# A change to a kernel

A Trainium2 kernel in raw Bass. Each change is traced through the code before it is run; then its result is given, and at the end why.

## The inputs

From the reference program:

~~~python
kernel_name = 'mk_gnn_preln_d2_gnn_r8_59b4fa'
~~~

The reference program's inputs, by name, type and shape:

~~~text
x: float32 [6250, 128]
src: int32 [106250]
dst: int32 [106250]
edge_type_16: int32 [106250]
L0_gnn_W1: float32 [128, 128]
L0_gnn_b1: float32 [128]
L0_gnn_W2: float32 [128, 128]
L0_gnn_b2: float32 [128]
L1_gnn_edge_emb_W: float32 [16, 32]
L1_gnn_msg_W: float32 [128, 160]
L1_gnn_msg_b: float32 [128]
L1_gnn_upd_W: float32 [128, 128]
L1_gnn_upd_b: float32 [128]
L1_gnn_ln_g: float32 [128]
L1_gnn_ln_b: float32 [128]
~~~

## The kernel

This version passes the check below. Parts that the changes do not touch are left out, as marked.

~~~python
import concourse.bass as bass
from concourse import mybir
from contextlib import ExitStack
from collections import namedtuple
P = 128
C = 8
GE = C * P
GROUPS_STEP = 4
STEPS_MAIN = 13
BLOCK_C = GROUPS_STEP * C
GROUPS = 2 * STEPS_MAIN * GROUPS_STEP
Early = namedtuple("Early", "start v blocks groups first")
def gnn_program(nc, N, x, src, dst, first_dst, etype_cols, etype, W1T, b1, W2T, b2, embT, msgWT, msg_b,
# ... lines 14 to 21 left out
    F = x.shape[1]
    TILES = x.shape[0] // P
# ... lines 24 to 26 left out
    LAYERS = 3
    B = STEPS_MAIN
    NB = (B + 4, B + 4, B)
    OFF = (0, NB[0], NB[0] + NB[1])
    SORTED = max(NB)
    EXTRA = SORTED - B
    FIRST = tuple(n * GROUPS_STEP for n in NB)
    NG = tuple(GROUPS - f for f in FIRST)
    GOFF = (0, NG[0], NG[0] + NG[1])
# ... lines 36 to 42 left out
        at = sum(map(len, UNITS))
        UNITS.append(range(at, at + (7 if len(UNITS) < 4 else 6)))
    U, J = len(UNITS), 7
    assert sum(map(len, UNITS)) == BUCKETS and U % 2 == 0
    assert BLOCK_C == 32 and TILES == 49
    assert N + WIN_G <= COLS and N - 1 + WIN_B <= COLS
# ... lines 49 to 52 left out
    assert WIN_B == DIGIT * DIGIT
# ... lines 54 to 60 left out
        at = sum(map(len, PAIR_UNITS))
        PAIR_UNITS.append(range(at, at + (4 if len(PAIR_UNITS) < 4 else 3)))
    PAIR = 2 * U
    PAIRED = NB[1] // 2 * PAIR
    assert PAIR_UNITS[-1][0] >= TILES - 1 and PAIR_UNITS[-1][-1] - SPILL + 1 >= PAIR_UNITS[-1][0]
    assert len(PAIR_UNITS) == PAIR and sum(map(len, PAIR_UNITS)) == BUCKETS
    NEAR_HALVES = ((0, 4), (4, 3))
    ctx = ExitStack()
    with ctx:
# ... lines 70 to 80 left out
        near_tab = nc.dram_tensor("near_tab", (NB[0], P, BUCKETS, WIN_B), bf16, kind="Internal").ap()
# ... lines 82 to 152 left out
        htab = sb("htab", [P, TILES, K3 * F], bf16)
# ... lines 154 to 213 left out
        earlier = take([P, BC, TP], fp16, 2)
# ... lines 215 to 237 left out
        banks = ctx.enter_context(nc.psum_tensor("banks", [P, 8, 512], fp32))
# ... lines 239 to 253 left out
        y_ps = [banks[:, 2 + k, :].rearrange("p (t f) -> p t f", f=F) for k in range(2)]
# ... lines 255 to 284 left out
        group_added = sem("group_added")
# ... lines 286 to 335 left out
        y_made = sem("y_made")
        y_read = sem("y_read")
# ... lines 338 to 342 left out
        first_part = sem("first_part")
        rest_made = sem("rest_made")
        second_part = sem("second_part")
# ... lines 346 to 370 left out
        NV = len(UNITS_POST)
# ... lines 372 to 396 left out
        class Count:
            def __init__(self, eng, layer, b, first):
                self.K = b + OFF[layer]
# ... lines 400 to 402 left out
            def unit(self, u, last_step=False, since=0):
                return self(U, u + 1 - (U if last_step else 0) - OFF[since] * U)
            def before(self, times=1):
                return self(times, 0)
        def tiles_of(v):
            i, h = UNITS_POST[v]
            return range(i * STEP + HALVES[h][0], i * STEP + sum(HALVES[h]))
        def in_unit(v):
            return slice(tiles_of(v)[0], tiles_of(v)[-1] + 1)
# ... lines 412 to 416 left out
        part = lambda k: slice(k * F, (k + 1) * F)
        GROUP_HOT = (0, 2, 4, 6)
        def place(layer, k):
            return (k + 1) * NB[layer] * U // NG[layer] - 1
        PLACES = [[place(layer, k) for k in range(NG[layer])] for layer in range(LAYERS)]
        def group_at(layer, at):
            return PLACES[layer].index(at) if at in PLACES[layer] else None
        class Group:
            def __init__(self, layer, k):
                self.k, self.n, self.g = k, GOFF[layer] + k, FIRST[layer] + k
# ... lines 427 to 434 left out
        def added_with(b):
            return min(2 * (b // 2 + 1), NB[1])
        def early_units(layer):
            half = node_of(FIRST[layer])
            ready = []
            for v in range(NV):
                begin, end = tiles_of(v)[0] * P, (tiles_of(v)[-1] + 1) * P + MARGIN
                if end <= half:
                    blocks = [b for b in range(NB[layer]) if node_of(b * GROUPS_STEP) >= end]
                    ready += [((added_with(b - 1) if layer == 1 else b) * U + 1, v, b, 0) for b in blocks[:1]]
                elif begin >= half + MARGIN:
                    groups = [k for k in range(NG[layer]) if node_of(FIRST[layer] + k) >= end]
                    ready += [(PLACES[layer][k - 1] + 2, v, 0, k) for k in groups[:1]]
            units = []
            for start, v, b, k in sorted(ready):
                if layer == 1:
                    start, first = max([start] + [e.start + APART for e in units[-1:]]), None
                    if start + later(12) >= NB[layer] * U:
                        continue
                else:
                    free = max([0] + [e.first + 2 for e in units[-1:]])
                    first = [at >= start for at in PLACES[layer][free:]].index(True) + free
                    if first + 1 >= NG[layer]:
                        continue
                    start = PLACES[layer][first + 1]
                    if start + 6 >= NB[layer] * U:
                        continue
                units.append(Early(start, v, b, k, first))
            return units
        EARLY = (None, early_units(1), early_units(2))
# ... lines 465 to 470 stand in the diff
            for i, e in enumerate(EARLY[2]):
                if k - e.first in (0, 1):
                    return i, k - e.first
            return None
        def halves_before(k):
            return sum(2 if k > e.first + 1 else 1 if k > e.first else 0 for e in EARLY[2])
        def half_tiles(i, half):
            t = tiles_of(EARLY[2][i].v)
            return t[0:2] if half == 0 else t[2:]
        def at_least(layer):
            low = [0] * GROUPS
            for e in EARLY[layer]:
                end = (tiles_of(e.v)[-1] + 1) * P
                for b in range(NB[layer]):
                    if e.groups == 0 and b >= e.blocks:
                        low[b * GROUPS_STEP] = max(low[b * GROUPS_STEP], end)
                for k in range(NG[layer]):
                    if k >= e.groups:
                        low[FIRST[layer] + k] = max(low[FIRST[layer] + k], end)
            return low
# ... lines 491 to 499 left out
        r_of = lambda i: r_e[i % 2] if i < NE[1] else r_t[i - NE[1]]
        o_of = lambda i: o_e[i % 2] if i < NE[1] else o_t[i - NE[1]]
        LAST = tuple(n * U for n in NB)
# ... lines 503 to 507 left out
        def near_stores(k):
            return 16 * len(range(k, NB[0] * U, NEAR_SLOTS))
        AGAIN = (0, 21, 12)
        AGAIN_AT = (0, 0, AGAIN[1] * NE[1])
        ADD_AT = [min([k for k in range(NG[2]) if PLACES[2][k] >= e.start + 9] + [NG[2] - 1]) for e in EARLY[2]]
        LOAD_AT = [max(PLACES[2][e.first] - 4, EARLY[2][i - 3].start + 13 if i >= 3 else 0) for i, e in enumerate(EARLY[2])]
        assert all(at <= PLACES[2][e.first] for at, e in zip(LOAD_AT, EARLY[2]))
        @block.sync
        def _(sp):
# ... lines 517 to 541 left out
            def store_first(i):
                for h in range(2):
                    sp.wait_ge(parts_ready[h], i + 1)
                    sp.dma_start(tab_v[0][:, tiles(i, h), :], htab[:, tiles(i, h), :]).then_inc(stored[h], 16)
            def store_tables(layer):
                for v in range(NV):
                    h = UNITS_POST[v][1]
                    sp.wait_ge(parts_ready[h], layer * STEPS + v // 2 + 1)
                    sp.dma_start(tab_v[layer][:, in_unit(v), :], htab[:, in_unit(v), :]).then_inc(stored[h], 16)
            def store_h2(i):
                v = ORDER[1][i]
# ... lines 553 to 557 left out
                sp.dma_start(h2_tab[:, in_unit(v), :], rows_[:, 0:len(tiles_of(v)), :]).then_inc(h2_stored[i % 2], 16)
            def store_y(i):
                v = ORDER[1][i]
                sp.wait_ge(y_read, i + 1)
                sp.dma_start(tab_v[2][:, in_unit(v), :], o_of(i)[:, 0:len(tiles_of(v)), :]).then_inc(y_stored[i % 2], 16)
            def store_parts(i):
                v = ORDER[1][i]
                sp.wait_ge(third_part, i + 1)
                sp.dma_start(parts_tab[:, in_unit(v), :], parts_e[i % 2][:, 0:len(tiles_of(v)), :]).then_inc(parts_stored[i % 2], 16)
# ... lines 567 to 573 left out
            def load_h2(i):
                v = ORDER[2][i]
                if i >= 3:
                    sp.wait_ge(out_stored[i % 3], 16 * (i // 3))
                sp.dma_start(z_e[i % 3][:, 0:len(tiles_of(v)), :], h2_tab[:, in_unit(v), :]).then_inc(h2_loaded[i % 3], 16)
            def store_out(i):
                v = ORDER[2][i]
                sp.wait_ge(out_ready, i + 1)
                sp.dma_start(out_v[:, in_unit(v), :], z_e[i % 3][:, 0:len(tiles_of(v)), :]).then_inc(out_stored[i % 3], 16)
# ... lines 583 to 600 left out
            def load_near(n):
                if n >= NB[1] * U:
                    return
                if n >= RING:
                    sp.wait_ge(unit_summed, OFF[1] * U + n - RING + 1)
# ... lines 606 to 613 left out
            for layer in range(LAYERS):
# ... lines 615 to 638 left out
                unrolled(NB[layer], step)
# ... lines 640 to 655 left out
                if layer == 1:
                    for at in range(LAST[1], LAST[1] + later(16) + 1):
                        early_stores(at)
                    sp.wait_ge(far_known, 1)
                    with sp.If(sp.value_load(flag[0:1, 0:1], min_val=0, max_val=P) > 0):
# ... lines 661 to 665 left out
                        for i, e in enumerate(EARLY[1]):
# ... lines 667 to 669 left out
                            sp.dma_start(xres[:, in_unit(e.v), :], x_v[:, in_unit(e.v), :]).then_inc(again_in, 16)
                            sp.wait_ge(again, AGAIN[1] * (i + 1))
                            sp.dma_start(h2_tab[:, in_unit(e.v), :], h2_e[0][:, 0:n, :]).then_inc(again_stored, 16)
                            sp.dma_start(tab_v[2][:, in_unit(e.v), :], o_e[0][:, 0:n, :]).then_inc(again_stored, 16)
                            sp.dma_start(parts_tab[:, in_unit(e.v), :], parts_e[0][:, 0:n, :]).then_inc(again_stored, 16)
# ... lines 675 to 677 left out
                    sp.wait_ge(unit_summed, U * (OFF[1] + NB[1]))
                    sp.wait_ge(sums_ready, 2)
                    for e in EARLY[1]:
                        sp.dma_start(htab[:, in_unit(e.v), :], parts_tab[:, in_unit(e.v), :]).then_inc(parts_loaded, 16)
# ... lines 682 to 688 left out
            for at in range(LAST[2], LAST[2] + 13):
# ... lines 690 to 692 left out
            with sp.If(sp.value_load(flag[0:1, 0:1], min_val=0, max_val=P) > 0):
                sp.wait_ge(block_added, OFF[2] + NB[2])
# ... lines 695 to 703 left out
                for i, e in enumerate(EARLY[2]):
                    n = len(tiles_of(e.v))
                    sp.dma_start(own[:, 0:n, :], h2_tab[:, in_unit(e.v), :]).then_inc(again_in, 16)
                    sp.wait_ge(again, AGAIN_AT[2] + AGAIN[2] * (i + 1))
                    sp.dma_start(out_v[:, in_unit(e.v), :], own[:, 0:n, :]).then_inc(again_stored, 16)
# ... lines 709 to 717 left out
        def _(pool):
# ... lines 719 to 740 left out
            nc.gpsimd.affine_select(out=digit_mask[:, :, :], in_=digit_mask[:, :, :], compare_op=ALU.not_equal, fill=1.0,
                                    base=0, pattern=[[-1, DIGIT], [0, DIGIT]], channel_multiplier=1).then_inc(consts, 1)
            nc.gpsimd.affine_select(out=ident[:, :], in_=ident[:, :], compare_op=ALU.not_equal, fill=1.0,
                                    base=0, pattern=[[-1, P]], channel_multiplier=1).then_inc(consts, 1)
            nc.gpsimd.affine_select(out=below[:, :], in_=below[:, :], compare_op=ALU.is_gt, fill=0.0,
                                    base=0, pattern=[[1, P]], channel_multiplier=-1).then_inc(consts, 1)
            def second_of_unit(v):
                pool.wait_ge(rest_made, v + 1)
                nc.gpsimd.tensor_copy(htab[:, in_unit(v), part(1)], r_u[v % SLOTS][:, 0:len(tiles_of(v)), :])\
                    .then_inc(second_part, 1)
            def clear_sums(layer):
                for i, v in enumerate(ORDER[1] if layer == 1 else range(NV)):
                    own = tiles_of(v)
                    if layer == 0 and i >= 3:
                        second_of_unit(i - 3)
                    if layer == 1:
                        pool.wait_ge(sums_ready, 2)
                    pool.wait_ge(products_done, layer * NV + i + 1)
                    nc.gpsimd.memset(agg[:, own[0] * P:(own[-1] + 1) * P], 0.0).then_inc(sums_cleared, 1)
                nc.gpsimd.memset(agg[:, TILES * P:], 0.0).then_inc(sums_cleared, 1)
# ... lines 761 to 766 stand in the diff
                        pool.wait_ge(y_stored[k], 16 * len(range(k, NV, 2)))
                    return
                for h in range(2):
                    pool.wait_ge(stored[h], 16 * STEPS * (layer + 1))
            def gather(layer, to, cols, done):
                for c in range(C):
                    nc.gpsimd.indirect_dma_start(
                        out=to[:, c, :], out_offset=None, in_=tab[layer],
                        in_offset=bass.IndirectOffsetOnAxis(ap=cols[:, c:c + 1], axis=0)).then_inc(done, 16)
            for k, values in enumerate((LOW, HIGH)):
                for own, value in runs(values):
                    last = nc.gpsimd.memset(limits[:, k, own], float(value))
            last.then_inc(limits_made, 1)
            for i in range(STEPS):
                for h in range(2):
                    pool.wait_ge(rest_h[h], i + 1)
                    nc.gpsimd.tensor_copy(htab[:, tiles(i, h), part(1)], rslot[h]).then_inc(second_h[h], 1)
                for h in range(2):
                    pool.wait_ge(second_h[h], i + 1)
                    nc.gpsimd.tensor_tensor(htab[:, tiles(i, h), part(2)], rslot[h], htab[:, tiles(i, h), part(1)], ALU.subtract)\
                        .then_inc(parts_ready[h], 1)
            def add_rows(z, v):
                n = len(tiles_of(v))
                return nc.gpsimd.tensor_tensor(z[:, 0:n, :], z[:, 0:n, :], xres[:, in_unit(v), :], ALU.add)
            def last_sum(i):
                pool.wait_ge(z_scaled, i + 1)
                pool.wait_ge(x_biased, NV)
                add_rows(z_e[i % 3], ORDER[2][i]).then_inc(out_ready, 1)
            for layer in range(LAYERS):
                to = rows_f if layer == 2 else rows
                for k in range(NG[layer]):
# ... lines 798 to 834 left out
        def _(act):
# ... lines 836 to 846 left out
            def first_parts(i, h, layer, what, value):
                what.then_inc(h_ready[h], 1)
                act.wait_ge(h_ready[h], i * 2 + (layer * 2 * STEPS + 1))
                nc.scalar.activation(htab[:, tiles(i, h), part(0)], value[h], ACT.Copy).then_inc(h_ready[h], 1)
            x_tiles = lambda j, t: xres[:, t, :]
            def make_rows():
                act.wait_ge(code_T_stored, 32 * B)
                for v in range(NV + 1):
                    if v < NV:
                        act.wait_ge(rinv_ready, 1 if v < 2 else 2)
                        act.wait_ge(products_done, v + 1)
                        if v >= SLOTS:
                            act.wait_ge(rest_made, v - SLOTS + 1)
# ... lines 860 to 863 left out
                    if v > 0:
                        act.wait_ge(rows_scaled, v)
                        nc.scalar.activation(htab[:, in_unit(v - 1), part(0)], h_u[(v - 1) % SLOTS][:, 0:len(tiles_of(v - 1)), :],
                                             ACT.Copy).then_inc(first_part, 1)
            def standard_deviation(layer, i):
                own = in_unit(ORDER[layer][i])
                act.wait_ge(stats_known, (layer - 1) * NV + i + 1)
                nc.scalar.activation(std[:, own], var[:, own], ACT.Sqrt, bias=eps[:, 0:1]).then_inc(std_known, 1)
            def relu_rows(i, to):
                for j, t in enumerate(tiles_of(ORDER[1][i])):
# ... lines 874 to 883 left out
            def source_turned(i):
                n = len(tiles_of(ORDER[1][i])) * P
                act.wait_ge(turn_done, i + 1)
                if i >= 2:
                    act.wait_ge(y_made, i - 1)
                ps = early_turn_ps if i < NE[1] else turn_ps[(i - NE[1]) % 2]
                nc.scalar.activation(turned[i % 2][:, 0:n], ps[:, 0:n], ACT.Copy).then_inc(turn_read, 1)
            def source_products(i):
                n = len(tiles_of(ORDER[1][i]))
                act.wait_ge(y_made, i + 1)
                if 2 <= i < NE[1]:
                    act.wait_ge(y_stored[i % 2], 16 * (i // 2))
                    act.wait_ge(rest_made, NV + i - 1)
                ps = early_y_ps if i < NE[1] else y_ps[(i - NE[1]) % 2]
                nc.scalar.activation(o_of(i)[:, 0:n, :], ps[:, 0:n, :], ACT.Copy).then_inc(y_read, 1)
            def parts_of(i):
                v = ORDER[1][i]
                return parts_e[i % 2][:, 0:len(tiles_of(v)), :] if i < NE[1] else htab[:, in_unit(v), :]
            def source_first(i):
                n = len(tiles_of(ORDER[1][i]))
                act.wait_ge(y_read, i + 1)
                if 2 <= i < NE[1]:
                    act.wait_ge(parts_stored[i % 2], 16 * (i // 2))
                nc.scalar.activation(parts_of(i)[:, :, part(0)], o_of(i)[:, 0:n, :], ACT.Copy).then_inc(first_part, 1)
            def source_second(i):
                n = len(tiles_of(ORDER[1][i]))
                act.wait_ge(rest_made, NV + i + 1)
                nc.scalar.activation(parts_of(i)[:, :, part(1)], r_of(i)[:, 0:n, :], ACT.Copy).then_inc(second_part, 1)
            def early_sources(at):
                for i, e in enumerate(EARLY[1]):
# ... lines 914 to 919 left out
                    if at == e.start + later(9):
                        source_products(i)
                        source_first(i)
                    if at == e.start + later(11):
                        source_second(i)
            def sources_again():
                for i, e in enumerate(EARLY[1]):
                    n = len(tiles_of(e.v))
                    first = AGAIN[1] * i
                    own = in_unit(e.v)
                    act.wait_ge(again, first + 7)
                    nc.scalar.activation(std[:, own], var[:, own], ACT.Sqrt, bias=eps[:, 0:1]).then_inc(again, 1)
                    act.wait_ge(again, first + 10)
                    relu_rows(i, h_e[0]).then_inc(again, 1)
                    act.wait_ge(again, first + 14)
                    nc.scalar.activation(turned[0][:, 0:n * P], early_turn_ps[:, 0:n * P], ACT.Copy).then_inc(again, 1)
                    act.wait_ge(again, first + 16)
                    nc.scalar.activation(o_e[0][:, 0:n, :], early_y_ps[:, 0:n, :], ACT.Copy).then_inc(again, 1)
                    act.wait_ge(again, first + 17)
                    nc.scalar.activation(parts_e[0][:, 0:n, part(0)], o_e[0][:, 0:n, :], ACT.Copy).then_inc(again, 1)
# ... lines 940 to 946 stand in the diff
                        source_rows(s - 1)
                    if NE[1] <= s - 2 < NV:
# ... lines 949 to 957 stand in the diff
                                                scale=rstd[2][:, t:t + 1])
                return last
            def last_rows(i):
                act.wait_ge(norm_known, NV + i + 1)
                unit_rows(i, z_e[i % 3]).then_inc(normalised, 1)
            def early_last(at):
                for i, e in enumerate(EARLY[2]):
                    if at == e.start + 3:
                        standard_deviation(2, i)
                    if at == e.start + 5:
                        last_rows(i)
            def last_again():
                for i, e in enumerate(EARLY[2]):
                    first = AGAIN_AT[2] + AGAIN[2] * i
                    own = in_unit(e.v)
                    act.wait_ge(again, first + 6)
                    nc.scalar.activation(std[:, own], var[:, own], ACT.Sqrt, bias=eps[:, 0:1]).then_inc(again, 1)
                    act.wait_ge(again, first + 9)
                    unit_rows(i, z_again).then_inc(again, 1)
            def tail_last():
# ... lines 978 to 1010 left out
            for layer in range(LAYERS):
# ... lines 1012 to 1031 left out
                unrolled(NB[layer], step)
# ... lines 1033 to 1050 left out
        def _(pe):
            def mm(to, left, right, start=True, stop=True):
                return nc.tensor.matmul(to, left, right, start=start, stop=stop)
            def window_sum(layer, s):
                to = sum_ps[s if layer else 0]
                for c in range(C):
# ... lines 1057 to 1059 left out
                    for k in range(K3):
                        last = mm(to, rows[s][:, c, part(k)], hot_b[s][:, c, :],
# ... lines 1062 to 1111 left out
            def near_sum(to, from_, first, u, buckets):
                for j in buckets:
                    t = UNITS[u][j]
                    for k in range(K3):
                        last = mm(to, htab[:, row_tile(first, t), part(k)], from_[:, j, :],
# ... lines 1117 to 1127 left out
            def pick(c, u, j):
# ... lines 1129 to 1132 left out
                for k in range(K3):
                    mm(to, left, htab[:, tile, part(k)], k == 0, False)
# ... lines 1135 to 1138 left out
            def unit_products(layer, i, ps):
                for j, t in enumerate(tiles_of(ORDER[layer][i])):
                    last = mm(ps[:, j, :], agg[:, nodes_of(t)], (None, w2, wu)[layer][:, :])
                return last
            def unit_turns(i, ps, rows_):
                for j, _ in enumerate(tiles_of(ORDER[1][i])):
                    last = nc.tensor.transpose(ps[:, j * P:(j + 1) * P], rows_[:, j, :], ident[:, :])
                return last
            def unit_y(i, ps, turned_):
                for j, _ in enumerate(tiles_of(ORDER[1][i])):
                    last = mm(ps[:, j, :], turned_[:, j * P:(j + 1) * P], wm[:, :])
                return last
            def early_products(at):
                for i, e in enumerate(EARLY[1]):
                    if at == e.start:
                        if e.blocks:
                            pe.wait_ge(block_added, OFF[1] + e.blocks)
                        if e.groups:
                            pe.wait_ge(group_added, GOFF[1] + e.groups)
# ... lines 1158 to 1160 left out
                    if at == e.start + later(5):
                        pe.wait_ge(normalised, i + 1)
                        if i > 0:
                            pe.wait_ge(y_read, i)
                        unit_turns(i, early_turn_ps, h_e[i % 2]).then_inc(turn_done, 1)
                    if at == e.start + later(7):
                        pe.wait_ge(turn_read, i + 1)
                        unit_y(i, early_y_ps, turned[i % 2]).then_inc(y_made, 1)
# ... lines 1169 to 1175 left out
            for layer in range(LAYERS):
# ... lines 1177 to 1194 left out
                def near_unit(n, before, now):
                    for h in range(2):
                        if n < NB[0] * U:
# ... lines 1198 to 1200 left out
                def loaded_unit(n, firsts):
                    pair, s = divmod(n, PAIR)
                    pe.wait_ge(near_loaded[ring_slot(n)], 16 * (n // RING + 1))
                    if s == 0 and pair >= 2:
                        pe.wait_ge(block_added, OFF[1] + 2 * (pair - 1))
# ... lines 1206 to 1208 left out
                    else:
                        own = PAIR_UNITS[s]
                        for t in range(own[0], min(own[-1] + 1, TILES)):
                            for k in range(K3):
                                last = mm(to, htab[:, t, part(k)], from_[:, :, t - own[0], :],
                                          (t, k) == (0, 0), (t, k) == (TILES - 1, K3 - 1))
                        spilled = range(TILES, BUCKETS) if s == PAIR - 1 else ()
                        for b, first in enumerate(firsts):
                            for t in spilled:
                                for k in range(K3):
                                    last = mm(spill_ps[pair % 2][:, b, :], htab[:, row_tile(first, t), part(k)],
# ... lines 1220 to 1222 left out
                def step(b, first):
                    nonlocal before
                    c = Count(pe, layer, b, first)
                    if layer != 1 or b % 2 == 0:
                        firsts[:] = [pe.value_load(first_tile[0:1, bass.ds(k * GROUPS_STEP, 1)], min_val=0,
                                                   max_val=TILES - SPILL)
                                     for k in ((b, b + 1) if layer == 1 and b + 1 < NB[1] else (b,))]
                    c.first_tile = firsts[0]
                    for u in range(U):
                        k = group_at(layer, b * U + u)
# ... lines 1233 to 1255 left out
                        if k is None:
# ... lines 1257 to 1259 left out
                        if this.n > 0:
                            pe.wait_ge(group_added, this.n)
# ... lines 1262 to 1272 left out
                        if layer == 2 and unit_at(k) is not None:
                            i, half = unit_at(k)
                            if EARLY[2][i].blocks:
                                pe.wait_ge(block_added, OFF[2] + EARLY[2][i].blocks)
# ... lines 1277 to 1282 left out
                    if layer == 0 and b == NB[0] - 1:
                        near_unit(NB[0] * U, before, before)
# ... lines 1285 to 1296 left out
                unrolled(NB[layer], step)
# ... lines 1298 to 1324 left out
                                unit_turns(i, early_turn_ps, h_e[0]).then_inc(again, 1)
                                pe.wait_ge(again, first + 15)
                                unit_y(i, early_y_ps, turned[0]).then_inc(again, 1)
                weight = (w1, w2, wu)[layer]
                pe.wait_ge(sums_ready, layer + 1)
                if layer == 2:
                    for i in range(NE[2], NV):
                        unit_products(2, i, post_ps[i - NE[2]]).then_inc(products_done, 1)
                    continue
                if layer == 1:
                    for i in range(NE[1], NV):
                        unit_products(1, i, post_ps[i - NE[1]]).then_inc(products_done, 1)
                    for s in range(NE[1], NV + 1):
                        if s < NV:
                            pe.wait_ge(normalised, s + 1)
                            j = s - NE[1]
                            if j >= 2:
                                pe.wait_ge(turn_read, s - 1)
                            unit_turns(s, turn_ps[j % 2], h_of(s)).then_inc(turn_done, 1)
                        if s > NE[1]:
                            i = s - 1
                            pe.wait_ge(turn_read, i + 1)
                            pe.wait_ge(y_read, i - 1)
                            unit_y(i, y_ps[(i - NE[1]) % 2], turned[i % 2]).then_inc(y_made, 1)
                    continue
                for t in range(SOON):
                    last = mm(degree_ps[:, t:t + 1], cnt[:, nodes_of(t)], ident[:, 0:1])
                last.then_inc(degree_done, 1)
                for v in range(NV):
                    if v >= 4:
                        pe.wait_ge(rows_scaled, v - 3)
                    for j, t in enumerate(tiles_of(v)):
                        mm(post_ps[v % 4][:, j, :], agg[:, nodes_of(t)], weight[:, :], True, False)
                        last = mm(post_ps[v % 4][:, j, :], cnt[:, nodes_of(t)], b1_row[:, :], False, True)
                    last.then_inc(products_done, 1)
                    if v == 1:
                        pe.wait_ge(count_rows_in, 16)
                        pe.wait_ge(rinv_ready, 1)
                        mm(degree_ps[:, SOON:], count_rows[:, :], ident[0:TILES, SOON:TILES]).then_inc(degree_done, 1)
        @block.vector
        def _(dve):
            steps = Steps(dve)
            V = nc.vector
            def chained(*instructions):
                for make in instructions:
                    steps.done(make())
# ... lines 1371 to 1396 left out
            def rests(i, layer, value, first=False):
                for h in range(2):
# ... lines 1399 to 1401 left out
                    V.tensor_tensor(rslot[h], value[h], htab[:, tiles(i, h), part(0)], ALU.subtract).then_inc(rest_h[h], 1)
# ... lines 1403 to 1549 left out
            def sort_turned(b, n, stored_before):
                dve.wait_ge(code_T_done, n)
                if stored_before is not None:
# ... lines 1553 to 1641 left out
            def unit_x(i):
                dve.wait_ge(x_in, 16)
                steps.done(add_b2(ORDER[1][i]))
            def unit_stats(i):
                v = ORDER[1][i]
# ... lines 1647 to 1669 left out
            def unit_moments(layer, i):
                own = in_unit(ORDER[layer][i])
                steps.wait()
                steps.done(spread_of(own))
                steps.wait()
                steps.done(squares_of(own))
                steps.wait()
                variance_of(own).then_inc(stats_known, 1)
            def unit_norm(layer, i):
                own = in_unit(ORDER[layer][i])
                dve.wait_ge(std_known, (layer - 1) * NV + i + 1)
                chained(lambda: V.reciprocal(rstd[layer][:, own], std[:, own]))
                shift_of(layer, own).then_inc(norm_known, 1)
            def source_biased(i):
                v = ORDER[1][i]
                n = len(tiles_of(v))
                dve.wait_ge(normalised, i + 1)
                if i >= 2:
                    dve.wait_ge(h2_stored[i % 2], 16 * (i // 2))
                V.tensor_tensor(h2_e[i % 2][:, 0:n, :], h_e[i % 2][:, 0:n, :], all_of(upd_all, v), ALU.add).then_inc(h2_made, 1)
                V.tensor_tensor(xres[:, in_unit(v), :], xres[:, in_unit(v), :], all_of(b_all, v), ALU.add).then_inc(x_biased, 1)
# ... lines 1691 to 1696 stand in the diff
                if i < NE[1]:
                    dve.wait_ge(h2_made, i + 1)
                V.tensor_tensor(r_of(i)[:, 0:n, :], o_of(i)[:, 0:n, :], parts_of(i)[:, :, part(0)], ALU.subtract)\
                    .then_inc(rest_made, 1)
            def source_third(i):
                n = len(tiles_of(ORDER[1][i]))
                dve.wait_ge(second_part, NV + i + 1)
                V.tensor_tensor(parts_of(i)[:, :, part(2)], r_of(i)[:, 0:n, :], parts_of(i)[:, :, part(1)], ALU.subtract)\
                    .then_inc(third_part, 1)
            def early_rows(at):
                for i in range(NE[1], NV):
                    if at == 40 + 8 * (i - NE[1]) + 4:
                        unit_x(i)
                for i, e in enumerate(EARLY[1]):
                    if at == e.start + later(1):
                        unit_x(i)
                    if at == e.start + later(2):
                        unit_stats(i)
                        unit_moments(1, i)
                    if at == e.start + later(4):
                        unit_norm(1, i)
                    if at == e.start + later(7):
                        source_biased(i)
                    if at == e.start + later(10):
                        source_rest(i)
                    if at == e.start + later(12):
                        source_third(i)
            def rows_again():
                for i, e in enumerate(EARLY[1]):
                    n, own = len(tiles_of(e.v)), in_unit(e.v)
# ... lines 1727 to 1752 left out
                    V.tensor_tensor(r_e[0][:, 0:n, :], o_e[0][:, 0:n, :], parts_e[0][:, 0:n, part(0)], ALU.subtract).then_inc(again, 1)
                    dve.wait_ge(again, first + 20)
                    V.tensor_tensor(parts_e[0][:, 0:n, part(2)], r_e[0][:, 0:n, :], parts_e[0][:, 0:n, part(1)], ALU.subtract)\
                        .then_inc(again, 1)
            def last_stats(i):
                dve.wait_ge(z2_made, 2 * min(i + 1, NE[2]) + max(0, i + 1 - NE[2]))
                for j, t in enumerate(tiles_of(ORDER[2][i])):
                    last = V.bn_stats(stats[:, t, :], z_e[i % 3][:, j, :])
                steps.done(last)
            def row_biased(j):
                v = TAIL[1][j]
                V.tensor_tensor(xres[:, in_unit(v), :], xres[:, in_unit(v), :], all_of(b_all, v), ALU.add).then_inc(x_biased, 1)
            def loaded_rows(i):
                v = ORDER[2][i]
# ... lines 1767 to 1770 left out
            def last_scaled(i):
                v = ORDER[2][i]
# ... lines 1773 to 1788 left out
            def last_again():
                for i, e in enumerate(EARLY[2]):
                    n, own, z = len(tiles_of(e.v)), in_unit(e.v), z_again
# ... lines 1792 to 1818 left out
            def far_edges(piece):
# ... lines 1820 to 1822 left out
                now = (NB[0] - B) * BC
# ... lines 1824 to 1881 left out
            now = (NB[0] - B) * BC
            far_n = None
            for layer in range(LAYERS):
                def window_add(at, size, ps, cps, groups, blocks, added, counted, spill=None):
                    base = dve.value_load(base_all[0:1, bass.ds(at, 1)], min_val=0, max_val=N)
                    window = bass.ds(base, size)
                    if groups:
                        dve.wait_ge(group_added, groups)
                    if blocks:
                        dve.wait_ge(block_added, blocks)
                    if spill is not None:
# ... lines 1893 to 1900 left out
                def group_add(k, blocks):
                    this = Group(layer, k)
                    dve.wait_ge(summed[this.ring], this.done)
                    slot = this.slot if layer else 0
                    window_add(this.g, WIN_G, sum_ps[slot], cnt_ps[slot], this.n, blocks, group_added, group_counted)
                    if layer == 2 and unit_at(k) is not None:
                        i, half = unit_at(k)
                        if half == 0:
                            loaded_rows(i)
                        for j, t in enumerate(half_tiles(i, half)):
                            last = add_sum(z_e[i % 3][:, 2 * half + j, :], spare_ps[j], t)
                        last.then_inc(z2_made, 1)
                def block_add(b, groups):
                    blocks = OFF[layer] + b
                    dve.wait_ge(unit_summed, (OFF[1] + added_with(b) if layer == 1 else blocks + 1) * U)
                    if layer == 0:
                        dve.wait_ge(block_counted, blocks + 1)
                        if b + 1 < B:
                            dve.wait_ge(code_T_done, b + 2)
                    ps = pair_ps[b // 2 % 2][:, b % 2, :] if layer == 1 else bsum_ps[layer][b % 2]
                    spill = spill_ps[b // 2 % 2][:, b % 2, :] if layer == 1 and b * U < PAIRED else None
                    window_add(b * GROUPS_STEP, WIN_B, ps, bcnt_ps, groups, blocks, block_added, block_counted_in, spill)
                def groups_before(at):
                    return GOFF[layer] + sum(place <= at - behind for place in PLACES[layer])
                behind = 2 if layer == 0 else 1
                cleared_at = 2 if layer == 0 else 2 + layer * (2 * STEPS + 1)
                def main(b, first):
# ... lines 1928 to 1965 left out
                    def sort_step(u):
# ... lines 1967 to 1982 left out
                        elif u == 3 and b + 1 < NB[0]:
# ... lines 1984 to 1999 left out
                        if b == NB[0] - 1 and u >= 3:
# ... lines 2001 to 2003 left out
                    for u in range(U):
                        at = b * U + u
                        hot_next, done = group_at(layer, at + 1), group_at(layer, at - behind)
                        add_at = (2, 0, 0)[layer]
                        if layer == 0 and at + 1 < NB[0] * U:
# ... lines 2009 to 2011 left out
                        if hot_next is not None:
# ... lines 2013 to 2015 left out
                        if layer == 1:
                            blocks = OFF[1] + (b // 2 * 2 if at > b // 2 * PAIR else max(b // 2 * 2 - 2, 0))
                        else:
                            blocks = OFF[layer] + (b if u > add_at else max(b - 1, 0))
                        if layer == 2 and u > 0 and u in GROUP_HOT:
                            group_rows(GROUP_HOT.index(u))
                        if done is not None:
                            if done == 0:
                                dve.wait_ge(sums_cleared, cleared_at)
                            group_add(done, blocks)
                        if layer == 1:
                            if at % PAIR == 0 and not first:
                                for k in (b - 2, b - 1):
                                    block_add(k, groups_before(at))
                        elif u == add_at and not first:
                            block_add(b - 1, groups_before(at))
                        if layer == 0:
                            sort_step(u)
                        if layer == 2 and u == 0:
                            group_rows(0)
                        if layer == 1:
                            if at in (16, 17):
                                types_of_rows(at - 16)
                            early_rows(at)
                        elif layer == 2:
# ... lines 2041 to 2050 stand in the diff
                dve.wait_ge(block_added, OFF[layer] + NB[layer])
                dve.wait_ge(block_counted_in, NB[0])
                if layer == 0:
                    dve.wait_ge(far_known, 1)
                    far_n = dve.value_load(flag[0:1, 0:1], min_val=0, max_val=P)
                with dve.If(far_n > 0):
                    ADDS = 3 * WINDOWS + 1
                    if layer == 0:
                        V.memset(cnt, 0.0).then_inc(counts_cleared, 1)
                        dve.wait_ge(counts_cleared, 1)
                    if layer == 2:
                        V.tensor_copy(far[:, extra], far_group[:, :]).then_inc(far_swapped, 1)
                        dve.wait_ge(far_swapped, 1)
                    def fb_group(g, first):
                        V.tensor_copy(fb_idx_cols[:, :], src_all[:, bass.ds(g * C, C)]).then_inc(fb_idx, 1)
                        if layer == 2:
                            dve.wait_ge(fb_types_in, g * 16 + 16)
                            make_types_hot(0).then_inc(fb_types_hot, 1)
                        dve.wait_ge(fb_gathered, g * (16 * C) + 16 * C * (layer * GROUPS + 1))
                        if layer == 2:
# ... lines 2071 to 2078 left out
                            if layer == 0:
                                make_hot(layer, 1, all_w)
                            make_hot(layer, 0, far_w[:, :]).then_inc(fb_hot, 1)
                            dve.wait_ge(fb_hot, at)
                            if layer == 0:
                                V.tensor_single_scalar(all_w, all_w, float(-P), op=ALU.add)
                            V.tensor_single_scalar(far_w[:, :], far_w[:, :], float(-P), op=ALU.add).then_inc(fb_added, 1)
                            dve.wait_ge(fb_summed, at)
                            window = bass.ds(w * P, P)
                            V.tensor_tensor(agg[:, window], agg[:, window], sum_ps[0], ALU.add).then_inc(fb_added, 1)
                            if layer == 0:
                                V.tensor_tensor(cnt[:, window], cnt[:, window], cnt_ps[0], ALU.add).then_inc(fb_added, 1)
                            else:
                                dve.engine_nop().then_inc(fb_added, 1)
                        loop(dve, WINDOWS, fb_window)
                    loop(dve, GROUPS, fb_group)
                    dve.wait_ge(fb_added, (layer + 1) * ADDS * GROUPS)
                    if layer == 1:
                        rows_again()
                        dve.wait_ge(again_stored, 48 * NE[1])
# ... lines 2099 to 2104 stand in the diff
                        dve.wait_ge(degree_done, k + 1)
                        steps.done(V.tensor_single_scalar(has[:, own], degree_ps[:, own], 1.0, op=ALU.min))
                        chained(lambda: V.tensor_single_scalar(rinv[:, own], degree_ps[:, own], 1.0, op=ALU.max))
                        V.reciprocal(rinv[:, own], rinv[:, own]).then_inc(rinv_ready, 1)
                def unit_rest(v):
                    n = len(tiles_of(v))
                    dve.wait_ge(first_part, v + 1)
                    if v >= SLOTS:
                        dve.wait_ge(parts_ready[UNITS_POST[v - SLOTS][1]], STEPS + (v - SLOTS) // 2 + 1)
                    V.tensor_tensor(r_u[v % SLOTS][:, 0:n, :], h_u[v % SLOTS][:, 0:n, :], htab[:, in_unit(v), part(0)],
                                    ALU.subtract).then_inc(rest_made, 1)
                def unit_third(v):
                    dve.wait_ge(second_part, v + 1)
                    V.tensor_tensor(htab[:, in_unit(v), part(2)], r_u[v % SLOTS][:, 0:len(tiles_of(v)), :],
                                    htab[:, in_unit(v), part(1)], ALU.subtract).then_inc(parts_ready[UNITS_POST[v][1]], 1)
                if layer == 0:
                    for k in range(NEAR_SLOTS):
                        dve.wait_ge(near_stored[k], near_stores(k))
                    for s in range(NV + 1):
                        if s < NV:
                            unit_rest(s)
                        if s > 0:
                            unit_third(s - 1)
                    continue
                if layer == 1:
                    for s in range(NE[1], NV + 1):
                        if s < NV:
                            unit_stats(s)
                            unit_moments(1, s)
                        if s > NE[1]:
# ... lines 2135 to 2140 stand in the diff
                    dve.wait_ge(third_part, NV)
                    for k in range(2):
                        dve.wait_ge(y_stored[k], 16 * len(range(k, NV, 2)))
                    continue
                for s in range(NE[2], NV + 3):
                    if s < NV:
                        i = s
                        loaded_rows(i)
                        dve.wait_ge(products_done, 2 * NV + i - NE[2] + 1)
                        for j, t in enumerate(tiles_of(ORDER[2][i])):
                            last = add_sum(z_e[i % 3][:, j, :], post_ps[i - NE[2]][:, j, :], t)
                        last.then_inc(z2_made, 1)
                        last_stats(i)
                        unit_moments(2, i)
                    if NE[2] <= s - 1 < NV:
                        unit_norm(2, s - 1)
                    if NE[2] <= s - 2 < NV:
                        last_scaled(s - 2)
def kernel(**inputs):
    import numpy as np
# ... lines 2161 to 2164 left out
    N, F = a["x"].shape
    E = a["src"].shape[0]
    assert (GROUPS - 1) * GE < E <= GROUPS * GE
# ... lines 2168 to 2197 left out
~~~

## The check

Each version is built for the chip and then run in the instruction-level simulator with its race detector on. The run must end, and the outputs must be finite and agree with the reference within bounds. A version can fail by a data race, a semaphore race, a deadlock, NaN or inf, wrong values, a read of memory that it has not written, or a refusal by the build. The simulator fills memory that was never written with NaN and refuses most reads of bytes that still belong to an earlier tile.

## Change 1, to the kernel above

~~~diff
--- before.py
+++ after.py
@@ -465,6 +465,7 @@
         NE = (0, len(EARLY[1]), len(EARLY[2]))
         TAIL = [None] + [[v for v in range(NV) if v not in [e.v for e in EARLY[layer]]] for layer in (1, 2)]
         ORDER = [None] + [[e.v for e in EARLY[layer]] + TAIL[layer] for layer in (1, 2)]
+        assert PLACES[1][-1] == NB[1] * U - 1 and PLACES[1][-2] < NB[1] * U - 1 and (GOFF[1] + NG[1] - 1) % 2 == 1
         assert len(TAIL[1]) <= 4 and len(TAIL[2]) <= 3
         z_again = z_e[(NE[2] + 2) % 3]
         def unit_at(k):
@@ -761,6 +762,14 @@
                 if layer == 0:
                     for v in range(NV - 3, NV):
                         second_of_unit(v)
+                else:
+                    for i in range(NE[1], NV):
+                        second_of_tail(i)
+            def second_of_tail(i):
+                own = in_unit(ORDER[1][i])
+                pool.wait_ge(rest_made, NV + i + 1)
+                nc.gpsimd.tensor_copy(htab[:, own, part(1)], r_of(i)[:, 0:len(tiles_of(ORDER[1][i])), :])\
+                    .then_inc(second_part, 1)
             def table_complete(layer):
                 if layer == 2:
                     for k in range(2):
@@ -940,7 +949,7 @@
                     act.wait_ge(again, first + 19)
                     nc.scalar.activation(parts_e[0][:, 0:n, part(1)], r_e[0][:, 0:n, :], ACT.Copy).then_inc(again, 1)
             def tail_sources():
-                for s in range(NE[1], NV + 5):
+                for s in range(NE[1], NV + 3):
                     if s < NV:
                         standard_deviation(1, s)
                     if NE[1] <= s - 1 < NV:
@@ -949,9 +958,6 @@
                         source_turned(s - 2)
                     if NE[1] <= s - 3 < NV:
                         source_products(s - 3)
-                        source_first(s - 3)
-                    if NE[1] <= s - 4 < NV:
-                        source_second(s - 4)
             def unit_rows(i, z):
                 for j, t in enumerate(tiles_of(ORDER[2][i])):
                     last = nc.scalar.activation(z[:, j, :], z[:, j, :], ACT.Identity, bias=nmr[2][:, t:t + 1],
@@ -1691,6 +1697,10 @@
             def parts_of(i):
                 v = ORDER[1][i]
                 return parts_e[i % 2][:, 0:len(tiles_of(v)), :] if i < NE[1] else htab[:, in_unit(v), :]
+            def source_first(i):
+                dve.wait_ge(y_read, i + 1)
+                V.tensor_copy(parts_of(i)[:, :, part(0)], o_of(i)[:, 0:len(tiles_of(ORDER[1][i])), :])\
+                    .then_inc(first_part, 1)
             def source_rest(i):
                 n = len(tiles_of(ORDER[1][i]))
                 dve.wait_ge(first_part, NV + i + 1)
@@ -2041,10 +2051,14 @@
                             early_last(at)
                 owns = []
                 unrolled(NB[layer], main)
-                for at in range(LAST[layer] - behind, LAST[layer]):
-                    if group_at(layer, at) is not None:
-                        group_add(group_at(layer, at), OFF[layer] + NB[layer] - 1)
-                block_add(NB[layer] - 1, groups_before(LAST[layer]))
+                if layer == 1:
+                    block_add(NB[1] - 1, GOFF[1] + NG[1] - 1)
+                    dve.wait_ge(group_added, GOFF[1] + NG[1] - 1)
+                else:
+                    for at in range(LAST[layer] - behind, LAST[layer]):
+                        if group_at(layer, at) is not None:
+                            group_add(group_at(layer, at), OFF[layer] + NB[layer] - 1)
+                    block_add(NB[layer] - 1, groups_before(LAST[layer]))
                 if layer == 0:
                     dve.wait_ge(setup_done, 1)
                     V.tensor_copy(flag[0:1, 0:1], flag_ps).then_inc(far_known, 1)
@@ -2099,6 +2113,9 @@
                     elif layer == 2:
                         last_again()
                         dve.wait_ge(again_stored, 48 * NE[1] + 16 * NE[2])
+                if layer == 1:
+                    group_add(NG[1] - 1, OFF[1] + NB[1])
+                    dve.wait_ge(group_added, GOFF[1] + NG[1])
                 dve.engine_nop().then_inc(sums_ready, 1)
                 if layer == 0:
                     for k, own in enumerate((slice(0, SOON), slice(SOON, TILES))):
@@ -2135,6 +2152,7 @@
                             unit_norm(1, s - 1)
                     for s in range(NE[1], NV + 1):
                         if s < NV:
+                            source_first(s)
                             source_rest(s)
                         if s > NE[1]:
                             source_third(s - 1)
~~~

### Trace

1. The hunks in order.
 - Hunk 1 adds an assert on `PLACES[1]` and on the parity of the last layer 1 group.
 - Hunk 2 adds `second_of_tail` on Pool at the end of `clear_sums`: it reads `r_of(i)`, writes `htab` part 1, waits on `rest_made` and increments `second_part`.
 - Hunk 3 shortens the ACT tail loop to `NV + 3`.
 - Hunk 4 removes the tail calls of `source_first` and `source_second` from ACT.
 - Hunk 5 defines `source_first` on DVE: reads `o_of(i)`, writes `htab` part 0, increments `first_part`.
 - Hunk 6 makes layer 1 run `block_add(16, ...)` with one group fewer and leaves the last group out.
 - Hunk 7 puts `group_add(NG[1] - 1, ...)` after the far `If` and before `sums_ready`.
 - Hunk 8 calls `source_first(s)` before `source_rest(s)` in the DVE tail.

2. The assert. `B` = 13, so `NB` = (17, 17, 13), `GROUPS` = 104, `FIRST` = (68, 68, 52), `NG` = (36, 36, 52), `GOFF` = (0, 36, 72). Units of 7, 7, 7, 7, then 6, with pair units of 4, 4, 4, 4, then 3, agree at 52 buckets, `U` = 8, `PAIR` = 16. `place(1, 35)` = 36*136//36 - 1 = 135 = `NB[1] * U - 1`. `place(1, 34)` = 4760//36 - 1 = 131. The last group number is 71, odd. The assert holds.

3. Which adds remain after the main loop? `behind` is 1, so at `at` = 132 the loop adds group 34, and at 135 it looks for a place at 134 and finds none. Only group 35 (number 71) remains, as the old post-loop range found. Blocks 14 and 15 are added at `at` = 128. Block 16 waits for `unit_summed` of (17 + min(18, 17)) * 8 = 272, a count PE reaches in its own loop. Its group wait is 36 + 36 - 1 = 71, already supplied by group 34. Its blocks wait is 17 + 16 = 33, supplied by block 15. `b * U` = 128 is not below `PAIRED` = 128, so spill stays None. No cycle arises here.

4. Does the agg read-modify-write stay ordered on DVE? The Trainium skill's Vector page says DRAIN does not make a same-engine read after write safe. Block 16 waits for `group_added` 71; `dve.wait_ge(block_added, OFF[layer] + NB[layer])` waits for block 16 at 34. If the far branch runs, `dve.wait_ge(fb_added, ...)` covers its adds. The deferred `group_add(35, 34)` then waits for `group_added` 71 and `block_added` 34, and a wait for 72 stands before `sums_ready`. Each agg writer is fenced before the next reader.

5. Can the far branch overwrite the pending group 71? Group 71 has slot 1 by parity, and `window_sum` takes `sum_ps[s]`, `rows[s]`, `hot_b[s]`. In layer 1 the fallback DVE builds `make_hot(layer, 0, ...)` and reads `sum_ps[0]`; slot 1 is made only `if layer == 0`. Even a shared bank would lose no finished data, since the PSUM page says `first_mm` clears bits and not bytes. DVE no longer waits for the group 71 sum before the fallback, but slot 0 was last used by group 70, whose sum was waited for. The PE and Pool fallback waits at their heads are left out; a full `group_added` wait there cannot be judged.

6. Does `rows_again` need group 71? An early unit with `e.groups` = g ends below the first node of groups k >= g, and `at_least` raises their lower limits, `low`, to `end`. With k = 35 at or above any such g, group 71 writes no early unit column if its base keeps to that limit. The same bounds cover units with `blocks`, which end at or below `half`. Within those limits the recomputation reads complete columns.

7. Bank conflict from the new order: block 16's read of `pair_ps[0]` may overlap PE's sum of group 71 into `sum_ps[1]`. Are these in one bank? Their allocation is left out. In the passing loop a pair is read at multiples of 16 while PE moves on to later groups of both slots, so the layout already has to keep these apart; nothing printed shows a shared bank.

8. ACT tail trips. With range ending at `NV + 3`, the last s is NV + 2 and `source_products(NV - 1)` runs. NV is 14 (7 steps by two halves); with `len(TAIL[1]) <= 4`, `NE[1]` is at least 10. For i = 13 PE waits for `y_read` 12, satisfied by `source_products(11)`, which no longer waits on DVE. The removed calls carried waits on `y_read` and `rest_made`. The remaining calls write `std`, row buffers, `turned` and `o_t[j]`, with their own waits on `stats_known`, `norm_known`, `turn_done`, `y_made`. Tail `o_t` and `r_t` have one entry per unit, so no slot reuse depended on `rest_made`.

9. DVE `source_first(s)`. Bytes of `o_of(i)` come from ACT's `source_products(i)`, whose increment makes `y_read` i + 1; the copy waits for it. `source_rest(i)` waits for `first_part` NV + i + 1, after the copy's own increment, so the read of part 0 is fenced. `first_part` now has two producers: ACT for early units, DVE for tail. DVE's early `source_rest(NE[1] - 1)` waited for NV + NE[1], so every ACT increment precedes the first DVE one. No wait can be met by the wrong producer.

10. Pool `second_of_tail(i)`. It waits for `rest_made` NV + i + 1, made by the DVE write of `r_t`. Was ACT's last early `second_part` increment earlier? DVE's `source_third(NE[1] - 1)` waited for it before the tail began, and the tail `rest_made` follows in DVE order, so yes. DVE's `source_third(i)` waits for NV + i + 1 before it reads part 1. For the last unit: `rest_made` 28, `second_part` 28, then `third_part` 14. The operands are SBUF and the copy is the same kind as `second_of_unit`; GpSimd touches no PSUM.

11. Could Pool and DVE wait on each other? Pool first waits for `products_done` NV + i + 1 through 28, the last of which PE gives after `sums_ready` 2. DVE's tail waits on ACT, PE and SP products, none on `sums_cleared` until layer 2. `cleared_at` for layer 2 is 2 + 2 * 15 = 32, which is two calls of 15 increments, so `clear_sums` is not called for layer 2 and the `else` branch runs once. The nested names exist before the call.

12. Tail htab hazards. Layer 1 readers of htab finish on PE before its products, and `y_read` and `rest_made` descend from those. DMA stores of htab were waited for before the layer 1 gathers whose sums DVE consumed. Layer 2 readers after `third_part` see all parts, since its chain includes the DVE copy and the Pool copy. ACT work at the start of layer 2 is left out, so a buffer aliasing `r_t` there cannot be judged.

13. Weighing: the riskiest new access is the late read of `sum_ps[1]` after the far branch, closed by the odd parity and by `this.done` with `group_added` 71. The moved parts are fenced by `first_part`, `rest_made` and `second_part`. No printed line gives a fault; the residue is in hidden far-branch waits and ACT's layer 2 start. The forecast is a pass.

Verdict before the run: it passes the check (chance of passing: 82 in 100).

### Result

The version passed the check. It also gave the right result on a Trainium2 chip.

## Why change 1 passed

A near version failed with a data race:

~~~text
PsumBankConflict: PSUM bank conflict (core 0): Activation READ(banks) and the earlier DVE READ(banks) both use PSUM bank 2, partitions 0-31, and nothing orders them: the earlier instruction is DVE instruction #1600 and engine Activation is only synchronized with DVE instructions through #1597.
Prior Instruction I-31147 : DVE TensorCopy wait:S[y_made]>=11 out=[dt.bfloat16@htab_set+9600:[[18816, 128], [384, 3], [1, 128]]] in=[dt.float32@banks_set+1024:[[4096, 128], [1, 384]]]  update:S[first_part]++1
[cut]
~~~

From that version to this one:

~~~diff
--- before.py
+++ after.py
@@ -1352,6 +1352,4 @@
                             pe.wait_ge(turn_read, i + 1)
                             pe.wait_ge(y_read, i - 1)
-                            if i - 2 >= NE[1]:
-                                pe.wait_ge(first_part, NV + i - 1)
                             unit_y(i, y_ps[(i - NE[1]) % 2], turned[i % 2]).then_inc(y_made, 1)
                     continue
@@ -1701,6 +1699,6 @@
                 return parts_e[i % 2][:, 0:len(tiles_of(v)), :] if i < NE[1] else htab[:, in_unit(v), :]
             def source_first(i):
-                dve.wait_ge(y_made, i + 1)
-                V.tensor_copy(parts_of(i)[:, :, part(0)], y_ps[(i - NE[1]) % 2][:, 0:len(tiles_of(ORDER[1][i])), :])\
+                dve.wait_ge(y_read, i + 1)
+                V.tensor_copy(parts_of(i)[:, :, part(0)], o_of(i)[:, 0:len(tiles_of(ORDER[1][i])), :])\
                     .then_inc(first_part, 1)
             def source_rest(i):
@@ -1709,6 +1707,4 @@
                 if i < NE[1]:
                     dve.wait_ge(h2_made, i + 1)
-                else:
-                    dve.wait_ge(y_read, i + 1)
                 V.tensor_tensor(r_of(i)[:, 0:n, :], o_of(i)[:, 0:n, :], parts_of(i)[:, :, part(0)], ALU.subtract)\
                     .then_inc(rest_made, 1)
~~~

The place that could most easily have broken is the `source_first` moved to DVE. It waits for `y_read` and copies `o_of(i)`. For tail units that is SBUF `o_t`, written by ACT's `source_products(i)`, so ACT remains the tail's only reader of `y_ps`.

In the near version `source_first` waited only for `y_made` and read `y_ps[(i - NE[1]) % 2]`. ACT's `source_products(i)` waits for the same `y_made` and reads the same bank, so nothing ordered the two reads. The message names DVE #1600 with `S[y_made]>=11`, so i = 10. Its offset 1024, at 512 words a bank, is bank 2, which is `y_ps[0]`. Unit 10 is thus a tail unit, and `NE[1]` is at least 10 by step 8, so `NE[1]` = 10. The ACT read is likely `source_products(10)`; its instruction is cut.

The rule comes from the message and from the Trainium skill's PSUM page: two engines may not use one bank and quadrant together, reads against reads included.

The near version's PE wait on `first_part` guarded the bank only against the next `unit_y`. Its `y_read` wait stood in `source_rest`, after the copy. Now `y_read` guards both the copy and the bank's reuse by PE. Part 0 is fenced by `first_part` before `source_rest`, part 1 by `rest_made` and `second_part`.

The trace in hindsight. The forecast was right. Step 9 decided it: the copy of `o_of(i)` waits for ACT's `y_read`. It never asked who reads the `y_ps` bank, and step 13 ranked `sum_ps[1]` riskiest instead.

Step 8, "which no longer waits on DVE": tail `source_products(11)` waits only for `y_made`, before and after; with `NE[1]` = 10 the first removed `source_second` came after it.

Step 11, "DVE's tail waits on ACT, PE and SP products": `source_third` now waits for Pool's `second_part`; no cycle, since PE issues all tail products before the turns. Also "two calls of 15 increments" gives 30; the 32 includes the constant 2.

Steps 5, 7, 12 and 13 lean on left-out lines: slots, bank allocation, fallback waits, ACT's layer 2 start. The pass settles the tail path; whether the far branch ran is not shown.

To carry over. When a copy of a matmul result moves to another engine, check whether its source is still a PSUM bank that the first engine also reads: a shared wait on the producer does not order the two readers, while a wait on the first reader's completion does.
